# Attention stage start-up: clearing the block-diagonal key buffer on the Vector engine instead of Pool

A Trainium2 kernel in raw Bass, reviewed for correctness before it was run.

## The reference

~~~python
import numpy as np
import jax
import jax.numpy as jnp
def _softmax(x, axis=-1):
    return jax.nn.softmax(x, axis=axis)
def _gelu(x):
    return jax.nn.gelu(x, approximate=True)
def _silu(x):
    return jax.nn.silu(x)
def _sigmoid(x):
    return jax.nn.sigmoid(x)
def _layernorm(x, axis=-1, eps=1e-05):
    m = jnp.mean(x, axis=axis, keepdims=True)
    v = jnp.var(x, axis=axis, keepdims=True)
    return (x - m) / jnp.sqrt(v + eps)
def _scatter_add(tgt, idx, src, axis=0):
    return tgt.at[idx].add(src)
def _segment_sum(src, seg, n):
    return jax.ops.segment_sum(src, seg, n)
kernel_name = 'mk_seq_preln_d1_jaxref_r4_368b89'
def setup_inputs(seed: int=0):
    np.random.seed(seed)
    _w = jnp.asarray
    def _L0_attn_setup():
        import jax, jax.numpy as jnp
        import numpy as np
        D_MODEL, D_INNER, D_STATE, D_CONV, DT_RANK = (256, 512, 16, 4, 64)
        BATCH, SEQLEN = (4, 512)
        def _silu(x):
            return x * jax.nn.sigmoid(x)
        def _mamba_forward(hidden_states, in_proj_w, conv_w, conv_b, x_proj_w, dt_proj_w, dt_proj_b, A_log, D, out_proj_w):
            B, L, _ = hidden_states.shape
            d_inner, d_conv = conv_w.shape
            d_state = A_log.shape[1]
            dt_rank = dt_proj_w.shape[1]
            xz = jnp.einsum('bld,ed->ble', hidden_states, in_proj_w)
            x, z = (xz[..., :d_inner], xz[..., d_inner:])
            x_pad = jnp.pad(x, ((0, 0), (d_conv - 1, 0), (0, 0)))
            x_conv = sum((x_pad[:, w:w + L, :] * conv_w[:, w] for w in range(d_conv))) + conv_b
            x_conv = _silu(x_conv)
            x_dbl = jnp.einsum('bld,ed->ble', x_conv, x_proj_w)
            dt_in = x_dbl[..., :dt_rank]
            Bv = x_dbl[..., dt_rank:dt_rank + d_state]
            Cv = x_dbl[..., dt_rank + d_state:]
            delta = jax.nn.softplus(jnp.einsum('blr,dr->bld', dt_in, dt_proj_w) + dt_proj_b)
            A = -jnp.exp(A_log)
            def step(h, inp):
                d_t, B_t, C_t, u_t = inp
                dA = jnp.exp(d_t[:, :, None] * A)
                h = h * dA + (d_t * u_t)[:, :, None] * B_t[:, None, :]
                y = jnp.einsum('bdn,bn->bd', h, C_t)
                return (h, y)
            h0 = jnp.zeros((B, d_inner, d_state), dtype=hidden_states.dtype)
            xs = (jnp.swapaxes(delta, 0, 1), jnp.swapaxes(Bv, 0, 1), jnp.swapaxes(Cv, 0, 1), jnp.swapaxes(x_conv, 0, 1))
            _, ys = jax.lax.scan(step, h0, xs)
            y = jnp.swapaxes(ys, 0, 1) + x_conv * D
            y = y * _silu(z)
            return jnp.einsum('bld,md->blm', y, out_proj_w)
        key = jax.random.key(seed)
        ks = jax.random.split(key, 10)
        def n(k, shape, scale=1.0):
            return jax.random.normal(k, shape, dtype=jnp.float32) * scale
        A_log = jnp.log(jax.random.uniform(ks[7], (D_INNER, D_STATE), dtype=jnp.float32, minval=0.5, maxval=float(D_STATE)))
        return {'hidden_states': n(ks[0], (BATCH, SEQLEN, D_MODEL)), 'in_proj_w': n(ks[1], (2 * D_INNER, D_MODEL), D_MODEL ** (-0.5)), 'conv_w': n(ks[2], (D_INNER, D_CONV), D_CONV ** (-0.5)), 'conv_b': n(ks[3], (D_INNER,), 0.1), 'x_proj_w': n(ks[4], (DT_RANK + 2 * D_STATE, D_INNER), D_INNER ** (-0.5)), 'dt_proj_w': n(ks[5], (D_INNER, DT_RANK), DT_RANK ** (-0.5)), 'dt_proj_b': n(ks[6], (D_INNER,), 0.5), 'A_log': A_log, 'D': jnp.ones((D_INNER,), dtype=jnp.float32), 'out_proj_w': n(ks[8], (D_MODEL, D_INNER), D_INNER ** (-0.5))}
    _L0_attn_in = _L0_attn_setup()
    def _L0_ffn_setup():
        import jax, jax.numpy as jnp
        import numpy as np
        S_LEN, BATCH, HIDDEN = (512, 2, 256)
        N_HEADS, N_KV = (16, 8)
        N_EXP, TOP_K, CAP_F = (8, 2, 1.25)
        FFN = 1024
        HEAD_DIM = HIDDEN // N_HEADS
        Q_PER_KV = N_HEADS // N_KV
        EPS = 1e-05
        NEG = -1000000000.0
        def _ln(x, w, b):
            mu = jnp.mean(x, -1, keepdims=True)
            var = jnp.var(x, -1, keepdims=True)
            return (x - mu) * jax.lax.rsqrt(var + EPS) * w + b
        def _forward(hidden_states, ln1_weight, ln1_bias, ln2_weight, ln2_bias, qkv_weight, proj_weight, router_weight, moe_w1, moe_w2):
            S, B, H = hidden_states.shape
            ln1 = _ln(hidden_states, ln1_weight, ln1_bias)
            qkv = (ln1 @ qkv_weight.T).reshape(S, B, N_KV, (Q_PER_KV + 2) * HEAD_DIM)
            q_dim = Q_PER_KV * HEAD_DIM
            q = qkv[..., :q_dim].reshape(S, B, N_HEADS, HEAD_DIM)
            k = jnp.repeat(qkv[..., q_dim:q_dim + HEAD_DIM], Q_PER_KV, axis=2)
            v = jnp.repeat(qkv[..., q_dim + HEAD_DIM:], Q_PER_KV, axis=2)
            scores = jnp.einsum('sbhd,tbhd->bhst', q, k) / jnp.sqrt(jnp.float32(HEAD_DIM))
            causal = jnp.tril(jnp.ones((S, S), bool))
            attn = jax.nn.softmax(jnp.where(causal[None, None], scores, NEG), axis=-1)
            attn_out = jnp.einsum('bhst,tbhd->sbhd', attn, v).reshape(S, B, H)
            hidden_after_attn = hidden_states + attn_out @ proj_weight.T
            x = _ln(hidden_after_attn, ln2_weight, ln2_bias).reshape(-1, H)
            N = S * B
            probs = jax.nn.softmax(x.astype(jnp.float32) @ router_weight, axis=-1)
            top_p, top_i = jax.lax.top_k(probs, TOP_K)
            top_p = top_p / jnp.sum(top_p, -1, keepdims=True)
            flat_exp = top_i.reshape(-1)
            order = jnp.argsort(flat_exp)
            sorted_exp = flat_exp[order]
            counts = jnp.bincount(sorted_exp, length=N_EXP)
            offsets = jnp.concatenate([jnp.zeros((1,), counts.dtype), jnp.cumsum(counts)])
            within = jnp.arange(N * TOP_K) - offsets[sorted_exp]
            cap = int(np.ceil(N * TOP_K / N_EXP * CAP_F))
            keep = within < cap
            slot = jnp.where(keep, sorted_exp * cap + within, N_EXP * cap)
            tok_id = order // TOP_K
            padded_tokens = jnp.zeros((N_EXP * cap + 1, H), x.dtype).at[slot].set(x[tok_id])[:-1]
            padded_probs = jnp.zeros((N_EXP * cap + 1,), jnp.float32).at[slot].set(top_p.reshape(-1)[order])[:-1]
            padded_ids = jnp.zeros((N_EXP * cap + 1,), jnp.int32).at[slot].set(tok_id.astype(jnp.int32))[:-1]
            exp_in = padded_tokens.reshape(N_EXP, cap, H)
            act = jax.nn.gelu(jnp.einsum('ech,ehf->ecf', exp_in, moe_w1), approximate=False)
            exp_out = jnp.einsum('ecf,efh->ech', act, moe_w2).reshape(N_EXP * cap, H)
            weighted = exp_out * padded_probs[:, None].astype(exp_out.dtype)
            moe = jnp.zeros((N, H), exp_out.dtype).at[padded_ids].add(weighted)
            return hidden_after_attn + moe.reshape(S, B, H)
        ks = jax.random.split(jax.random.key(seed), 6)
        qkv_out = N_KV * (Q_PER_KV + 2) * HEAD_DIM
        sc = 0.02
        return {'hidden_states': jax.random.normal(ks[0], (S_LEN, BATCH, HIDDEN), jnp.float32), 'ln1_weight': jnp.ones((HIDDEN,), jnp.float32), 'ln1_bias': jnp.zeros((HIDDEN,), jnp.float32), 'ln2_weight': jnp.ones((HIDDEN,), jnp.float32), 'ln2_bias': jnp.zeros((HIDDEN,), jnp.float32), 'qkv_weight': jax.random.normal(ks[1], (qkv_out, HIDDEN), jnp.float32) * sc, 'proj_weight': jax.random.normal(ks[2], (HIDDEN, HIDDEN), jnp.float32) * sc, 'router_weight': jax.random.normal(ks[3], (HIDDEN, N_EXP), jnp.float32) * sc, 'moe_w1': jax.random.normal(ks[4], (N_EXP, HIDDEN, FFN), jnp.float32) * sc, 'moe_w2': jax.random.normal(ks[5], (N_EXP, FFN, HIDDEN), jnp.float32) * sc}
    _L0_ffn_in = _L0_ffn_setup()
    _d = {'L0_attn_hidden_states': _L0_attn_in['hidden_states'], 'L0_attn_in_proj_w': _L0_attn_in['in_proj_w'], 'L0_attn_conv_w': _L0_attn_in['conv_w'], 'L0_attn_conv_b': _L0_attn_in['conv_b'], 'L0_attn_x_proj_w': _L0_attn_in['x_proj_w'], 'L0_attn_dt_proj_w': _L0_attn_in['dt_proj_w'], 'L0_attn_dt_proj_b': _L0_attn_in['dt_proj_b'], 'L0_attn_A_log': _L0_attn_in['A_log'], 'L0_attn_D': _L0_attn_in['D'], 'L0_attn_out_proj_w': _L0_attn_in['out_proj_w'], 'L0_ffn_ln1_weight': _L0_ffn_in['ln1_weight'], 'L0_ffn_ln1_bias': _L0_ffn_in['ln1_bias'], 'L0_ffn_ln2_weight': _L0_ffn_in['ln2_weight'], 'L0_ffn_ln2_bias': _L0_ffn_in['ln2_bias'], 'L0_ffn_qkv_weight': _L0_ffn_in['qkv_weight'], 'L0_ffn_proj_weight': _L0_ffn_in['proj_weight'], 'L0_ffn_router_weight': _L0_ffn_in['router_weight'], 'L0_ffn_moe_w1': _L0_ffn_in['moe_w1'], 'L0_ffn_moe_w2': _L0_ffn_in['moe_w2']}
    _x0 = _d['L0_attn_hidden_states']
    _d['L0_attn_hidden_states'] = jax.random.normal(jax.random.fold_in(jax.random.key(seed), 1), (16, 1024, 256), dtype=_x0.dtype)
    del _x0
    return _d
def reference(L0_attn_hidden_states, L0_attn_in_proj_w, L0_attn_conv_w, L0_attn_conv_b, L0_attn_x_proj_w, L0_attn_dt_proj_w, L0_attn_dt_proj_b, L0_attn_A_log, L0_attn_D, L0_attn_out_proj_w, L0_ffn_ln1_weight, L0_ffn_ln1_bias, L0_ffn_ln2_weight, L0_ffn_ln2_bias, L0_ffn_qkv_weight, L0_ffn_proj_weight, L0_ffn_router_weight, L0_ffn_moe_w1, L0_ffn_moe_w2):
    def _L0_attn_ref(hidden_states, in_proj_w, conv_w, conv_b, x_proj_w, dt_proj_w, dt_proj_b, A_log, D, out_proj_w):
        import jax, jax.numpy as jnp
        import numpy as np
        D_MODEL, D_INNER, D_STATE, D_CONV, DT_RANK = (256, 512, 16, 4, 64)
        BATCH, SEQLEN = (4, 512)
        def _silu(x):
            return x * jax.nn.sigmoid(x)
        def _mamba_forward(hidden_states, in_proj_w, conv_w, conv_b, x_proj_w, dt_proj_w, dt_proj_b, A_log, D, out_proj_w):
            B, L, _ = hidden_states.shape
            d_inner, d_conv = conv_w.shape
            d_state = A_log.shape[1]
            dt_rank = dt_proj_w.shape[1]
            xz = jnp.einsum('bld,ed->ble', hidden_states, in_proj_w)
            x, z = (xz[..., :d_inner], xz[..., d_inner:])
            x_pad = jnp.pad(x, ((0, 0), (d_conv - 1, 0), (0, 0)))
            x_conv = sum((x_pad[:, w:w + L, :] * conv_w[:, w] for w in range(d_conv))) + conv_b
            x_conv = _silu(x_conv)
            x_dbl = jnp.einsum('bld,ed->ble', x_conv, x_proj_w)
            dt_in = x_dbl[..., :dt_rank]
            Bv = x_dbl[..., dt_rank:dt_rank + d_state]
            Cv = x_dbl[..., dt_rank + d_state:]
            delta = jax.nn.softplus(jnp.einsum('blr,dr->bld', dt_in, dt_proj_w) + dt_proj_b)
            A = -jnp.exp(A_log)
            def step(h, inp):
                d_t, B_t, C_t, u_t = inp
                dA = jnp.exp(d_t[:, :, None] * A)
                h = h * dA + (d_t * u_t)[:, :, None] * B_t[:, None, :]
                y = jnp.einsum('bdn,bn->bd', h, C_t)
                return (h, y)
            h0 = jnp.zeros((B, d_inner, d_state), dtype=hidden_states.dtype)
            xs = (jnp.swapaxes(delta, 0, 1), jnp.swapaxes(Bv, 0, 1), jnp.swapaxes(Cv, 0, 1), jnp.swapaxes(x_conv, 0, 1))
            _, ys = jax.lax.scan(step, h0, xs)
            y = jnp.swapaxes(ys, 0, 1) + x_conv * D
            y = y * _silu(z)
            return jnp.einsum('bld,md->blm', y, out_proj_w)
        return _mamba_forward(hidden_states, in_proj_w, conv_w, conv_b, x_proj_w, dt_proj_w, dt_proj_b, A_log, D, out_proj_w)
    def _L0_ffn_ref(hidden_states, ln1_weight, ln1_bias, ln2_weight, ln2_bias, qkv_weight, proj_weight, router_weight, moe_w1, moe_w2):
        import jax, jax.numpy as jnp
        import numpy as np
        S_LEN, BATCH, HIDDEN = (512, 2, 256)
        N_HEADS, N_KV = (16, 8)
        N_EXP, TOP_K, CAP_F = (8, 2, 1.25)
        FFN = 1024
        HEAD_DIM = HIDDEN // N_HEADS
        Q_PER_KV = N_HEADS // N_KV
        EPS = 1e-05
        NEG = -1000000000.0
        def _ln(x, w, b):
            mu = jnp.mean(x, -1, keepdims=True)
            var = jnp.var(x, -1, keepdims=True)
            return (x - mu) * jax.lax.rsqrt(var + EPS) * w + b
        def _forward(hidden_states, ln1_weight, ln1_bias, ln2_weight, ln2_bias, qkv_weight, proj_weight, router_weight, moe_w1, moe_w2):
            S, B, H = hidden_states.shape
            ln1 = _ln(hidden_states, ln1_weight, ln1_bias)
            qkv = (ln1 @ qkv_weight.T).reshape(S, B, N_KV, (Q_PER_KV + 2) * HEAD_DIM)
            q_dim = Q_PER_KV * HEAD_DIM
            q = qkv[..., :q_dim].reshape(S, B, N_HEADS, HEAD_DIM)
            k = jnp.repeat(qkv[..., q_dim:q_dim + HEAD_DIM], Q_PER_KV, axis=2)
            v = jnp.repeat(qkv[..., q_dim + HEAD_DIM:], Q_PER_KV, axis=2)
            scores = jnp.einsum('sbhd,tbhd->bhst', q, k) / jnp.sqrt(jnp.float32(HEAD_DIM))
            causal = jnp.tril(jnp.ones((S, S), bool))
            attn = jax.nn.softmax(jnp.where(causal[None, None], scores, NEG), axis=-1)
            attn_out = jnp.einsum('bhst,tbhd->sbhd', attn, v).reshape(S, B, H)
            hidden_after_attn = hidden_states + attn_out @ proj_weight.T
            x = _ln(hidden_after_attn, ln2_weight, ln2_bias).reshape(-1, H)
            N = S * B
            probs = jax.nn.softmax(x.astype(jnp.float32) @ router_weight, axis=-1)
            top_p, top_i = jax.lax.top_k(probs, TOP_K)
            top_p = top_p / jnp.sum(top_p, -1, keepdims=True)
            flat_exp = top_i.reshape(-1)
            order = jnp.argsort(flat_exp)
            sorted_exp = flat_exp[order]
            counts = jnp.bincount(sorted_exp, length=N_EXP)
            offsets = jnp.concatenate([jnp.zeros((1,), counts.dtype), jnp.cumsum(counts)])
            within = jnp.arange(N * TOP_K) - offsets[sorted_exp]
            cap = int(np.ceil(N * TOP_K / N_EXP * CAP_F))
            keep = within < cap
            slot = jnp.where(keep, sorted_exp * cap + within, N_EXP * cap)
            tok_id = order // TOP_K
            padded_tokens = jnp.zeros((N_EXP * cap + 1, H), x.dtype).at[slot].set(x[tok_id])[:-1]
            padded_probs = jnp.zeros((N_EXP * cap + 1,), jnp.float32).at[slot].set(top_p.reshape(-1)[order])[:-1]
            padded_ids = jnp.zeros((N_EXP * cap + 1,), jnp.int32).at[slot].set(tok_id.astype(jnp.int32))[:-1]
            exp_in = padded_tokens.reshape(N_EXP, cap, H)
            act = jax.nn.gelu(jnp.einsum('ech,ehf->ecf', exp_in, moe_w1), approximate=False)
            exp_out = jnp.einsum('ecf,efh->ech', act, moe_w2).reshape(N_EXP * cap, H)
            weighted = exp_out * padded_probs[:, None].astype(exp_out.dtype)
            moe = jnp.zeros((N, H), exp_out.dtype).at[padded_ids].add(weighted)
            return hidden_after_attn + moe.reshape(S, B, H)
        return _forward(hidden_states, ln1_weight, ln1_bias, ln2_weight, ln2_bias, qkv_weight, proj_weight, router_weight, moe_w1, moe_w2)
    x = L0_attn_hidden_states
    x = x + _L0_attn_ref(_layernorm(x, axis=-1), L0_attn_in_proj_w, L0_attn_conv_w, L0_attn_conv_b, L0_attn_x_proj_w, L0_attn_dt_proj_w, L0_attn_dt_proj_b, L0_attn_A_log, L0_attn_D, L0_attn_out_proj_w)
    x = x + _L0_ffn_ref(_layernorm(x, axis=-1), L0_ffn_ln1_weight, L0_ffn_ln1_bias, L0_ffn_ln2_weight, L0_ffn_ln2_bias, L0_ffn_qkv_weight, L0_ffn_proj_weight, L0_ffn_router_weight, L0_ffn_moe_w1, L0_ffn_moe_w2)
    return x
_drawn_inputs = setup_inputs
def setup_inputs(seed=0):
    import zlib
    import numpy as np
    out = dict(_drawn_inputs(seed))
    spreads = {'L0_attn_D': (1.0, 0.2),
     'L0_ffn_ln1_weight': (1.0, 0.6),
     'L0_ffn_ln1_bias': (0.0, 0.8),
     'L0_ffn_ln2_weight': (1.0, 0.6),
     'L0_ffn_ln2_bias': (0.0, 0.537)}
    factors = {}
    for name, (base, spread) in spreads.items():
        noise = np.random.default_rng([zlib.crc32(name.encode()), seed]).standard_normal(out[name].shape)
        drawn = base * np.exp(spread * noise) if base else spread * noise
        out[name] = jnp.asarray(drawn.astype(out[name].dtype))
    for name, factor in factors.items():
        out[name] = (out[name] * factor).astype(out[name].dtype)
    return out
~~~

## The kernel before

This version passed the check below.

Parts that the change does not touch are left out, as marked.

~~~python
from contextlib import ExitStack
import concourse.bass as bass
from concourse import mybir
F32 = mybir.dt.float32
BF16 = mybir.dt.bfloat16
I32 = mybir.dt.int32
ALU = mybir.AluOpType
ACT = mybir.ActivationFunctionType
AXX = mybir.AxisListType.X
P = 128
S, L, H = 16, 1024, 256
TOKENS = S * L
DI, NS, R, TAPS = 512, 16, 64, 4
CH = DI // P
KH = H // P
T = 512
TB = T // P
HALVES = L // T
EPS = 1e-5
HEADS, KV, HD = 16, 8, 16
EXPERTS, TOPK, FFN = 8, 2, 1024
CAP = 5120
SB = 256
NB = (TOKENS * TOPK + EXPERTS * (SB - 1)) // SB
COLS = NB * SB // P
ROW = H + 2 * TOPK
W_RING, X_RING = 3, 3
class Allocator:
    def __init__(self, nc, ctx, prefix):
        self.nc, self.ctx, self.prefix = nc, ctx, prefix
    def sb(self, name, shape, dtype=F32):
        return self.ctx.enter_context(self.nc.sbuf_tensor(self.prefix + name, shape, dtype))
    def ps(self, name, shape, dtype=F32):
        return self.ctx.enter_context(self.nc.psum_tensor(self.prefix + name, shape, dtype))
    def sem(self, name):
        return self.ctx.enter_context(self.nc.semaphore(self.prefix + name))
# ... lines 37 to 43 left out
def mamba_stage(nc, x, w, x1, rows_bc):
    PASSES, SIDE_BANKS = 2, 3
    PC = CH // PASSES
    UNITS = PASSES * NS
    POSITIONS = UNITS * PC
    RING = 4
    POOL_UNITS = [u for u in range(UNITS) if u % 5 in (1, 3)]
    VECTOR_UNITS = [u for u in range(UNITS) if u not in POOL_UNITS]
    PU, VU = len(POOL_UNITS), len(VECTOR_UNITS)
    C_BUFFERS, V_BUFFERS = 3, 4
    C_BUFFER = [2 if k == PU - 1 and PU % 2 else k % 2 for k in range(PU)]
    V_BUFFER = [3 if k == VU - 1 else k % 3 for k in range(VU)]
    GATE_AT = 4
    REST = (None, 0, 1)
    SIDE = [("xnT", 0, 1), ("xnT", 1, 1), REST, REST, ("x", 0, KH), ("x", 1, KH), ("conv", 0, TAPS), ("x", 2, KH),
# ... lines 59 to 61 left out
    TAKE, TAKE_SILU = 3, 4
    VECTOR_KINDS = ("out",)
    SILU_KINDS = ("conv", "z")
# ... lines 65 to 67 left out
    OUTS, PREPS = len(out_uses), len(prep_uses)
# ... lines 69 to 79 left out
    STATS_AT = position_of["dt", 0] + 3
    NORMALISE_AT = STATS_AT + 8
    STORE_ROWS_AT = (position_of["dbl", 0] + 2 + TAKE) // PC
    DU_AT = ((position_of["dt", 1] + TAKE + 2) // PC + 3, (position_of["dt", 3] + TAKE + 2) // PC + 1)
# ... lines 84 to 98 left out
    with ExitStack() as ctx:
# ... lines 100 to 143 left out
        s_weights = sem("weights")
        s_const = sem("const")
        s_a = sem("a")
        s_diag = sem("diag")
# ... lines 148 to 196 left out
        def _(sp):
# ... lines 198 to 229 left out
            for dst, src in ((w_in[:], w["in_T"].rearrange("(k p) e -> p k e", p=P)),
# ... lines 231 to 235 left out
                sp.dma_start(dst, src).then_inc(s_weights, 16)
            sp.wait_ge(s_const, 5)
            w_xT = w["x_T"].rearrange("(c p) e -> p c e", p=P)
            for col, src in ((0, slice(0, R)), (R, slice(R + NS, R + 2 * NS)), (96, slice(R, R + NS))):
# ... lines 240 to 273 left out
        def _(pool):
            nc.gpsimd.memset(minus_half[:], -0.5).then_inc(s_const, 1)
            nc.gpsimd.memset(minus_one[:], -1.0).then_inc(s_const, 1)
            nc.gpsimd.memset(eps[:], EPS).then_inc(s_const, 1)
            nc.gpsimd.memset(ident[:], 0.0).then_inc(s_const, 1)
            nc.gpsimd.memset(w_x[:], 0.0).then_inc(s_const, 1)
            pool.wait_ge(s_const, 5)
            nc.gpsimd.affine_select(out=ident[:], in_=ident[:], compare_op=ALU.not_equal, fill=1.0,
                                    base=0, pattern=[[-1, P]], channel_multiplier=1).then_inc(s_const, 1)
            def inverse_deviation(q):
                wait(pool, stats_done, count(q, 2, 2))
# ... lines 285 to 336 left out
        def _(act):
            act.wait_ge(s_weights, 16 * 9)
            act.wait_ge(s_const, 6)
            nc.scalar.activation(a_neg[:], a_log[:], ACT.Exp).then_inc(s_a, 1)
            nc.scalar.mul(half_bias[:], vecs[:, 0, :], 0.5).then_inc(s_a, 1)
# ... lines 342 to 446 left out
        def _(dve):
            dve.wait_ge(s_weights, 16 * 9)
            dve.wait_ge(s_const, 6)
            for c in range(CH):
                for k in range(TAPS):
# ... lines 452 to 553 left out
        def _(pe):
            pe.wait_ge(s_diag, 1)
            pe.wait_ge(s_a, 4)
            pe.wait_ge(s_const, 6)
            pe.wait_ge(s_weights, 16 * 9)
            def bank_free(q, use, outs, preps):
# ... lines 560 to 655 left out
def attention_stage(nc, x1, w, out, n2, logits):
    PLACES = P
    BLOCKS = L // PLACES
    GL = 16
    PAIR = HEADS // KV
    GROUPS = PLACES // GL
    SP2 = S // GROUPS
    ITEMS = BLOCKS * GROUPS
    COLS = GL * PAIR * S
    SEGS = COLS // S
    X_RING, RES_RING, SIDE_BANKS, TURN_RING = 4, 3, 4, 3
    MADE_BY_POOL, MADE_BY_POOL_2 = 11, 2
    HALF = SP2 * H
    STATS, NORM, FRONT = 0, 1, 2
    KDIAG, VTURN, SCORES, VDIAG = 10, 10, 11, 11
    PROBS, OUTPUTS, TURN_BACK = 12, 13, 14
    RESIDUAL, PROJ, STATS2, NORM2, ROUTER = 21, 22, 23, 24, 26
    STEPS = ITEMS + ROUTER
# ... lines 674 to 682 left out
    with ExitStack() as ctx:
# ... lines 684 to 696 left out
        xa = sb("xa", [P, X_RING, SP2, H])
        stats = sb("stats", [P, 2, SP2, 6])
        moments = sb("moments", [P, 2, SP2, 2])
        rs = sb("rs", [P, ITEMS, SP2])
        shift = sb("shift", [P, ITEMS, SP2])
        rs_plus = sb("rs_plus", [P, ITEMS, SP2])
        rr = sb("rr", [P, 2, SP2])
        shift_n = sb("shift_n", [P, 2, SP2])
        tmp = sb("tmp", [P, SP2])
        minus_mean = sb("minus_mean", [P, SP2])
        n1 = sb("n1", [P, 2, SP2, H])
        xT = sb("xT", [P, 2, KH, SP2 * P])
        qT = sb("qT", [P, 2, PAIR, S, P])
        kT = sb("kT", [P, 2, P, S])
        vT = sb("vT", [P, 2, P, S])
        kx = sb("kx", [P, 2, KV, GL, S])
        vtr = sb("vtr", [P, TURN_RING, 2, GL, HD])
        vbd = sb("vbd", [P, 2, KV, GL, HD])
        mx = sb("mx", [P, 2, SEGS])
        sm = sb("sm", [P, 2, SEGS, S])
        inv = sb("inv", [P, 2, SEGS])
        pT = sb("pT", [P, 2, COLS])
        o_rows = sb("o_rows", [P, 2, SEGS, S])
        oT = sb("oT", [P, 2, P, PAIR * S])
        xr = sb("xr", [P, RES_RING, SP2, H])
        u = sb("u", [P, 2, SP2, H])
        u_plus = sb("u_plus", [P, 2, SP2, H])
        hid = sb("hid", [P, 2, SP2, H])
        out_base = sb("out_base", [P, 2, SP2, H])
        stats2 = sb("stats2", [P, 2, SP2, 6])
        moments2 = sb("moments2", [P, 2, SP2, 2])
        rs2 = sb("rs2", [P, 2, SP2])
        n2_sb = sb("n2", [P, 2, SP2, H])
        xT2 = sb("xT2", [P, 2, KH, SP2 * P])
        lg = sb("lg", [P, 2, S, EXPERTS])
        score = al.ps("score", [P, 2, COLS])
        pbank = al.ps("pbank", [P, COLS])
        obank = al.ps("obank", [P, COLS])
        side = al.ps("side", [P, SIDE_BANKS, 512])
        s_w = sem("weights")
        s_const = sem("const")
        cleared = sem("cleared")
        x_loaded = [sem("x_loaded%d" % r) for r in range(X_RING)]
        xr_loaded = [sem("xr_loaded%d" % r) for r in range(RES_RING)]
        k_placed = [sem("k_placed0"), sem("k_placed1")]
        v_placed = [sem("v_placed0"), sem("v_placed1")]
        base_stored = [sem("base_stored0"), sem("base_stored1")]
        n2_stored = [sem("n2_stored0"), sem("n2_stored1")]
        lg_stored = sem("lg_stored")
        stats_done = sem("stats_done")
        rs_done = sem("rs_done")
        n1_done = sem("n1_done")
        norm_made, norm_taken = sem("norm_made"), sem("norm_taken")
        q_made, q_taken = sem("q_made"), sem("q_taken")
        kv_made, kv_taken = sem("kv_made"), sem("kv_taken")
        v_turned = sem("v_turned")
        score_made = sem("score_made")
        centred = sem("centred")
        exp_done = sem("exp_done")
        inverse_done = sem("inverse_done")
        probs_made, probs_taken = sem("probs_made"), sem("probs_taken")
        out_made = sem("out_made")
        out_scaled = sem("out_scaled")
        back_made, back_taken = sem("back_made"), sem("back_taken")
        residual_done = sem("residual_done")
        proj_made, proj_taken = sem("proj_made"), sem("proj_taken")
        stats2_done = sem("stats2_done")
        rs2_done = sem("rs2_done")
        n2_done = sem("n2_done")
        norm2_made, norm2_taken = sem("norm2_made"), sem("norm2_taken")
        router_made, router_taken = sem("router_made"), sem("router_taken")
        x1_b = x1.rearrange("s (b p) m -> b p s m", p=P)
        base_b = out[0:TOKENS].rearrange("(s b p) m -> b p s m", s=S, p=P)
        n2_b = n2[:, 0:H].rearrange("(s b p) m -> b p s m", s=S, p=P)
        block = ctx.enter_context(nc.Block())
        def part(k):
            return k // GROUPS, slice(k % GROUPS * SP2, (k % GROUPS + 1) * SP2)
        def group(k):
            return k // GROUPS, slice(k % GROUPS * GL, (k % GROUPS + 1) * GL)
        def block_done(k):
            return (k // GROUPS + 1) * GROUPS
        def block_before_last(k):
            return (k // GROUPS - 1) * GROUPS
        def turns(k, ring, n=1):
            return 16 * n * (k // ring + 1)
        @block.sync
        def _(sp):
            def load_x(k):
                b, s = part(k)
                wait(sp, n1_done, k - X_RING + 1)
                sp.dma_start(xa[:, k % X_RING], x1_b[b][:, s]).then_inc(x_loaded[k % X_RING], 16)
            def place_keys(k):
                b, l = group(k)
                wait(sp, kv_taken, block_done(k))
                wait(sp, score_made, k - 1)
                for g in range(KV):
                    rows = slice(g * HD, (g + 1) * HD)
                    sp.dma_start(kx[rows, k % 2, g], kT[rows, b % 2, l]).then_inc(k_placed[k % 2], 16)
            def load_residual(k):
                b, s = part(k)
                wait(sp, residual_done, k - RES_RING + 1)
                sp.dma_start(xr[:, k % RES_RING], x1_b[b][:, s]).then_inc(xr_loaded[k % RES_RING], 16)
            def store_base(k):
                b, s = part(k)
                wait(sp, proj_taken, 2 * k + 2)
                sp.dma_start(base_b[b][:, s], out_base[:, k % 2]).then_inc(base_stored[k % 2], 16)
            def store_n2(k):
                b, s = part(k)
                wait(sp, n2_done, k + 1)
                sp.dma_start(n2_b[b][:, s], n2_sb[:, k % 2]).then_inc(n2_stored[k % 2], 16)
            for k in range(X_RING - 1):
                load_x(k)
            for dst, src in ((w_qkv[:], w["qkv_T"].rearrange("(k p) e -> p k e", p=P)),
                             (w_proj[:], w["proj_T"].rearrange("(a p) m -> p a m", p=P)),
                             (w_router[:], w["router"].rearrange("(k p) e -> p k e", p=P)),
                             (ln_vecs[:], w["ln_vecs"])):
                sp.dma_start(dst, src).then_inc(s_w, 16)
            sp.wait_ge(s_const, 8)
            for step in range(STEPS):
                for k in items(step, 2 - X_RING):
                    if k >= X_RING - 1:
                        load_x(k)
                for k in items(step, KDIAG):
                    place_keys(k)
                for k in items(step, RESIDUAL - 2):
                    load_residual(k)
                for k in items(step, PROJ + 1):
                    store_base(k)
                for k in items(step, NORM2 + 1):
                    store_n2(k)
                for k in items(step, ROUTER + 1):
                    if k % GROUPS == GROUPS - 1:
                        sp.wait_ge(router_taken, k + 1)
                        sp.dma_start(logits[k // GROUPS], lg[:, k // GROUPS % 2]).then_inc(lg_stored, 16)
            sp.wait_ge(router_taken, ITEMS)
            sp.dma_start(logits[BLOCKS - 1], lg[:, (BLOCKS - 1) % 2]).then_inc(lg_stored, 16)
            for done in base_stored + n2_stored:
                sp.wait_ge(done, 16 * (ITEMS // 2))
            sp.wait_ge(lg_stored, 16 * BLOCKS)
        @block.gpsimd
        def _(pool):
            nc.gpsimd.memset(minus_half[:], -0.5)
            nc.gpsimd.memset(minus_one[:], -1.0)
            nc.gpsimd.memset(one[:], 1.0)
            nc.gpsimd.memset(eps[:], EPS).then_inc(s_const, 1)
            nc.gpsimd.memset(ident[:], 0.0).then_inc(s_const, 1)
            nc.gpsimd.memset(rows_of[:], 0.0).then_inc(s_const, 1)
            nc.gpsimd.memset(causal[:], 0.0).then_inc(s_const, 1)
            pool.wait_ge(s_const, 4)
            nc.gpsimd.affine_select(out=ident[:], in_=ident[:], compare_op=ALU.not_equal, fill=1.0,
                                    base=0, pattern=[[-1, P]], channel_multiplier=1).then_inc(s_const, 1)
            nc.gpsimd.affine_select(out=rows_of[:], in_=rows_of[:], compare_op=ALU.not_equal, fill=1.0,
                                    base=0, pattern=[[0, PAIR], [-1, S]], channel_multiplier=1)
            nc.gpsimd.affine_select(out=causal[:], in_=causal[:], compare_op=ALU.is_ge, fill=-1.0e9,
                                    base=0, pattern=[[0, SEGS], [-1, S]], channel_multiplier=1).then_inc(s_const, 1)
            nc.gpsimd.memset(kx[:], 0.0).then_inc(s_const, 1)
            nc.gpsimd.memset(vbd[:], 0.0).then_inc(s_const, 1)
            def inverse_deviation(k):
                v, r, n = moments[:, k % 2, :, 1], rs[:, k], [MADE_BY_POOL * k]
                def then(ins, needed):
                    ins.then_inc(rs_done, 1)
                    n[0] += 1
                    if needed:
                        pool.wait_ge(rs_done, n[0])
                tt = nc.gpsimd.tensor_tensor
                wait(pool, stats_done, 2 * k + 2)
                wait(pool, n1_done, k - 1)
                then(tt(tmp[:], v, eps[:], ALU.add), False)
                then(tt(minus_mean[:], moments[:, k % 2, :, 0], minus_one[:], ALU.mult), True)
                then(tt(r, tmp[:], minus_half[:], ALU.pow), True)
                then(tt(tmp[:], v, r, ALU.mult), False)
                then(tt(shift[:, k], minus_mean[:], r, ALU.mult), False)
                then(tt(rs_plus[:, k], r, one[:], ALU.add), True)
                then(tt(tmp[:], tmp[:], r, ALU.mult), True)
                then(tt(tmp[:], tmp[:], eps[:], ALU.add), True)
                then(tt(rr[:, k % 2], tmp[:], minus_half[:], ALU.pow), True)
                then(tt(rr[:, k % 2], rr[:, k % 2], r, ALU.mult), True)
                then(tt(shift_n[:, k % 2], minus_mean[:], rr[:, k % 2], ALU.mult), True)
            def inverse_deviation_2(k):
                wait(pool, stats2_done, 2 * k + 2)
                wait(pool, n2_done, k - 1)
                nc.gpsimd.tensor_tensor(rs2[:, k % 2], moments2[:, k % 2, :, 1], eps[:], ALU.add).then_inc(rs2_done, 1)
                pool.wait_ge(rs2_done, MADE_BY_POOL_2 * k + 1)
                nc.gpsimd.tensor_tensor(rs2[:, k % 2], rs2[:, k % 2], minus_half[:], ALU.pow).then_inc(rs2_done, 1)
            def place_values(k):
                wait(pool, v_turned, k + 1)
                wait(pool, out_made, k - 1)
                for g in range(KV):
                    rows = slice(g * S, (g + 1) * S)
                    nc.gpsimd.dma_start(vbd[rows, k % 2, g], vtr[rows, k % TURN_RING, g % 2]).then_inc(v_placed[k % 2], 16)
            pool.wait_ge(s_const, 8)
            for step in range(STEPS):
                for k in items(step, STATS2):
                    inverse_deviation_2(k)
                for k in items(step, STATS):
                    inverse_deviation(k)
                for k in items(step, VDIAG):
                    place_values(k)
        @block.scalar
        def _(act):
            act.wait_ge(s_w, 16 * 4)
            act.wait_ge(s_const, 8)
            def normalise(k):
                wait(act, rs_done, MADE_BY_POOL * (k + 1))
                wait(act, norm_made, k - 1)
                for s in range(SP2):
                    ins = nc.scalar.activation(n1[:, k % 2, s], xa[:, k % X_RING, s], ACT.Identity,
                                               scale=rr[:, k % 2, s:s + 1], bias=shift_n[:, k % 2, s:s + 1])
                ins.then_inc(n1_done, 1)
            def take_norm(k):
                bank = side[:, side_index["norm", k] % SIDE_BANKS].rearrange("p (k c) -> p k c", k=KH)
                wait(act, norm_made, k + 1)
                wait(act, kv_made, k - 1)
                for m in range(KH):
                    ins = nc.scalar.activation(xT[:, k % 2, m], bank[:, m], ACT.Identity,
                                               scale=ln_vecs[:, 0, m:m + 1], bias=ln_vecs[:, 1, m:m + 1])
                ins.then_inc(norm_taken, 1)
            def take_q(k):
                b, s = part(k)
                bank = side[:, side_index["q", k] % SIDE_BANKS].rearrange("p (a s l) -> p a s l", a=PAIR, s=SP2)
                wait(act, q_made, k + 1)
                wait(act, score_made, block_before_last(k))
                nc.scalar.activation(qT[:, b % 2, :, s], bank, ACT.Copy, scale=HD ** -0.5).then_inc(q_taken, 1)
            def take_kv(k):
                b, s = part(k)
                bank = side[:, side_index["kv", k] % SIDE_BANKS].rearrange("p (t s l) -> p t s l", t=2, s=SP2)
                wait(act, kv_made, k + 1)
                wait(act, score_made, block_before_last(k))
                wait(act, v_turned, block_before_last(k))
                nc.scalar.copy(kT[:, b % 2, :, s].rearrange("p l s -> p s l"), bank[:, 0])
                nc.scalar.copy(vT[:, b % 2, :, s].rearrange("p l s -> p s l"), bank[:, 1]).then_inc(kv_taken, 1)
            def exponent(k):
                wait(act, centred, 2 * k + 2)
                nc.scalar.activation(sm[:, k % 2], sm[:, k % 2], ACT.Exp).then_inc(exp_done, 1)
            def take_probs(k):
                wait(act, probs_made, k + 1)
                wait(act, out_made, k - 1)
                nc.scalar.copy(pT[:, k % 2], pbank[:]).then_inc(probs_taken, 1)
            def take_back(k):
                b, l = group(k)
                wait(act, back_made, k + 1)
                wait(act, proj_made, block_before_last(k))
                nc.scalar.copy(oT[:, b % 2, l], side[:, side_index["back", k] % SIDE_BANKS].rearrange(
                    "p (l r) -> p l r", l=GL)).then_inc(back_taken, 1)
            def residual(k):
                wait(act, xr_loaded[k % RES_RING], turns(k, RES_RING))
                wait(act, rs_done, MADE_BY_POOL * (k + 1))
                wait(act, proj_taken, 2 * (k - 1))
                for s in range(SP2):
                    nc.scalar.activation(u[:, k % 2, s], xr[:, k % RES_RING, s], ACT.Identity,
                                         scale=rs[:, k, s:s + 1], bias=shift[:, k, s:s + 1])
                    ins = nc.scalar.activation(u_plus[:, k % 2, s], xr[:, k % RES_RING, s], ACT.Identity,
                                               scale=rs_plus[:, k, s:s + 1], bias=shift[:, k, s:s + 1])
                ins.then_inc(residual_done, 1)
            def take_norm2(k):
                bank = side[:, side_index["norm2", k] % SIDE_BANKS].rearrange("p (k c) -> p k c", k=KH)
                wait(act, norm2_made, k + 1)
                wait(act, router_made, k - 1)
                for m in range(KH):
                    ins = nc.scalar.activation(xT2[:, k % 2, m], bank[:, m], ACT.Identity,
                                               scale=ln_vecs[:, 2, m:m + 1], bias=ln_vecs[:, 3, m:m + 1])
                ins.then_inc(norm2_taken, 1)
            def take_router(k):
                b, s = part(k)
                wait(act, router_made, k + 1)
                wait(act, lg_stored, 16 * (b - 1))
                nc.scalar.copy(lg[:, b % 2, s], side[:, side_index["router", k] % SIDE_BANKS, 0:SP2 * EXPERTS].rearrange(
                    "p (s e) -> p s e", s=SP2)).then_inc(router_taken, 1)
            for step in range(STEPS):
                for k in items(step, FRONT):
                    take_norm(k)
                for k in items(step, PROBS):
                    take_probs(k)
                for k in items(step, ROUTER):
                    take_router(k)
                for k in items(step, RESIDUAL):
                    residual(k)
                for k in items(step, NORM):
                    normalise(k)
                for k in items(step, FRONT):
                    take_q(k)
                for k in items(step, SCORES):
                    exponent(k)
                for k in items(step, FRONT):
                    take_kv(k)
                for k in items(step, TURN_BACK):
                    take_back(k)
                for k in items(step, NORM2):
                    take_norm2(k)
        @block.vector
        def _(dve):
            dve.wait_ge(s_const, 8)
            def statistics(k):
                wait(dve, x_loaded[k % X_RING], turns(k, X_RING))
                wait(dve, rs_done, MADE_BY_POOL * (k - 1))
                for s in range(SP2):
                    ins = nc.vector.bn_stats(stats[:, k % 2, s], xa[:, k % X_RING, s])
                ins.then_inc(stats_done, 1)
                dve.wait_ge(stats_done, 2 * k + 1)
                for s in range(SP2):
                    ins = nc.vector.bn_aggr(moments[:, k % 2, s], stats[:, k % 2, s])
                ins.then_inc(stats_done, 1)
            def centre(k):
                scores = score[:, k % 2].rearrange("p (g t) -> p g t", t=S)
                wait(dve, score_made, k + 1)
                wait(dve, probs_made, k - 1)
                nc.vector.reduce_max(mx[:, k % 2], scores, axis=AXX).then_inc(centred, 1)
                dve.wait_ge(centred, 2 * k + 1)
                nc.vector.tensor_tensor(sm[:, k % 2], scores, mx[:, k % 2].unsqueeze(2).to_broadcast([P, SEGS, S]),
                                        ALU.subtract).then_inc(centred, 1)
            def inverse(k):
                wait(dve, exp_done, k + 1)
                wait(dve, out_scaled, k - 1)
                nc.vector.reduce_sum(inv[:, k % 2], sm[:, k % 2], axis=AXX).then_inc(inverse_done, 1)
                dve.wait_ge(inverse_done, 2 * k + 1)
                nc.vector.reciprocal(inv[:, k % 2], inv[:, k % 2]).then_inc(inverse_done, 1)
            def scale_output(k):
                wait(dve, out_made, k + 1)
                wait(dve, inverse_done, 2 * k + 2)
                wait(dve, back_made, k - 1)
                nc.vector.tensor_tensor(o_rows[:, k % 2], obank[:].rearrange("p (g t) -> p g t", t=S),
                                        inv[:, k % 2].unsqueeze(2).to_broadcast([P, SEGS, S]),
                                        ALU.mult).then_inc(out_scaled, 1)
            def turn_values(k):
                b, l = group(k)
                wait(dve, kv_taken, block_done(k))
                if k >= TURN_RING:
                    wait(dve, v_placed[(k - TURN_RING) % 2], turns(k - TURN_RING, 2, KV))
                nc.vector.transpose(vtr[:, k % TURN_RING].rearrange("p g l d -> p l g d"),
                                    vT[:, b % 2, l].unsqueeze(2).to_broadcast([P, GL, 2, S])).then_inc(v_turned, 1)
            def take_proj(k):
                bank = side[:, side_index["proj", k] % SIDE_BANKS].rearrange("p (s m) -> p s m", s=SP2)
                wait(dve, proj_made, k + 1)
                wait(dve, residual_done, k + 1)
                wait(dve, n2_done, k - 1)
                nc.vector.tensor_tensor(hid[:, k % 2], bank, u[:, k % 2], ALU.add).then_inc(proj_taken, 1)
                wait(dve, base_stored[k % 2], turns(k - 2, 2))
                nc.vector.tensor_tensor(out_base[:, k % 2], bank, u_plus[:, k % 2], ALU.add).then_inc(proj_taken, 1)
            def statistics_2(k):
                wait(dve, proj_taken, 2 * k + 1)
                wait(dve, n2_done, k - 1)
                for s in range(SP2):
                    ins = nc.vector.bn_stats(stats2[:, k % 2, s], hid[:, k % 2, s])
                ins.then_inc(stats2_done, 1)
                dve.wait_ge(stats2_done, 2 * k + 1)
                for s in range(SP2):
                    ins = nc.vector.bn_aggr(moments2[:, k % 2, s], stats2[:, k % 2, s])
                ins.then_inc(stats2_done, 1)
            def normalise_2(k):
                wait(dve, rs2_done, MADE_BY_POOL_2 * (k + 1))
                wait(dve, norm2_made, k - 1)
                wait(dve, n2_stored[k % 2], turns(k - 2, 2))
                for s in range(SP2):
                    ins = nc.vector.tensor_scalar(n2_sb[:, k % 2, s], hid[:, k % 2, s], moments2[:, k % 2, s, 0:1],
                                                  rs2[:, k % 2, s:s + 1], ALU.subtract, ALU.mult)
                ins.then_inc(n2_done, 1)
            for step in range(STEPS):
                for k in items(step, PROBS):
                    inverse(k)
                for k in items(step, NORM2):
                    normalise_2(k)
                for k in items(step, SCORES):
                    centre(k)
                for k in items(step, PROJ):
                    take_proj(k)
                for k in items(step, OUTPUTS):
                    scale_output(k)
                for k in items(step, STATS):
                    statistics(k)
                for k in items(step, VTURN):
                    turn_values(k)
                for k in items(step, STATS2):
                    statistics_2(k)
        @block.tensor
        def _(pe):
            pe.wait_ge(s_w, 16 * 4)
            pe.wait_ge(s_const, 8)
            TAKEN_BY = {"router": (router_taken, 1), "norm": (norm_taken, 1), "proj": (proj_taken, 2),
                        "q": (q_taken, 1), "kv": (kv_taken, 1), "back": (back_taken, 1), "norm2": (norm2_taken, 1)}
            def side_bank(kind, k):
                n = side_index[kind, k]
                if n >= SIDE_BANKS:
                    before, j = side_order[n - SIDE_BANKS]
                    taken, per = TAKEN_BY[before]
                    wait(pe, taken, per * (j + 1))
                return side[:, n % SIDE_BANKS]
            def scores(k):
                b, _ = group(k)
                wait(pe, centred, 2 * (k - 1))
                for r in range(4):
                    nc.tensor.matmul(score[32 * r:32 * r + 32, k % 2], rows_of[:].rearrange("p a s -> p (a s)"),
                                     causal[:].rearrange("p g t -> p (g t)"), start=True, stop=False)
                wait(pe, q_taken, block_done(k))
                wait(pe, k_placed[k % 2], turns(k, 2, KV))
                for l in range(GL):
                    r, col = 32 * (l % 4), P * (l // 4)
                    place = k % GROUPS * GL + l
                    ins = nc.tensor.matmul(score[r:r + 32, k % 2, col:col + P].rearrange("p (g t) -> p g t", t=S),
                                           qT[:, b % 2, :, :, place].rearrange("p a s -> p (a s)"),
                                           kx[:, k % 2, :, l], start=False, stop=(l >= GL - 4))
                ins.then_inc(score_made, 1)
            def turn_norm(kind, k, src, done, made):
                wait(pe, done, k + 1)
                bank = side_bank(kind, k)
                for m in range(KH):
                    for s in range(SP2):
                        col = (m * SP2 + s) * P
                        ins = nc.tensor.transpose(bank[:, col:col + P], src[:, k % 2, s, m * P:(m + 1) * P], ident[:])
                ins.then_inc(made, 1)
            def project_in(kind, k, parts, made):
                if kind == "q":
                    wait(pe, norm_taken, k + 1)
                bank = side_bank(kind, k)
                for j, m in enumerate(parts):
                    for c in range(KH):
                        ins = nc.tensor.matmul(bank[:, j * SP2 * P:(j + 1) * SP2 * P], w_qkv[:, c, m * P:(m + 1) * P],
                                               xT[:, k % 2, c], start=(c == 0), stop=(c == KH - 1))
                ins.then_inc(made, 1)
            def turn_probs(k):
                wait(pe, exp_done, k + 1)
                wait(pe, probs_taken, k)
                for c in range(4):
                    ins = nc.tensor.transpose(pbank[:, c * P:(c + 1) * P],
                                              sm[:, k % 2, c * KV:(c + 1) * KV].rearrange("p g t -> p (g t)"), ident[:])
                ins.then_inc(probs_made, 1)
            def outputs(k):
                wait(pe, probs_taken, k + 1)
                wait(pe, v_placed[k % 2], turns(k, 2, KV))
                wait(pe, out_scaled, k)
                for l in range(GL):
                    r, col = 32 * (l % 4), P * (l // 4)
                    ins = nc.tensor.matmul(obank[r:r + 32, col:col + P].rearrange("p (g d) -> p g d", d=HD),
                                           pT[:, k % 2, 32 * l:32 * l + 32], vbd[:, k % 2, :, l], start=True, stop=True)
                ins.then_inc(out_made, 1)
            def turn_back(k):
                wait(pe, out_scaled, k + 1)
                bank = side_bank("back", k)
                for c in range(4):
                    ins = nc.tensor.transpose(bank[:, c * P:(c + 1) * P],
                                              o_rows[:, k % 2, c * KV:(c + 1) * KV].rearrange("p g t -> p (g t)"), ident[:])
                ins.then_inc(back_made, 1)
            def project_out(k):
                b, s = part(k)
                wait(pe, back_taken, block_done(k))
                bank = side_bank("proj", k)
                for j in range(SP2):
                    for a in range(PAIR):
# ... lines 1144 to 1193 left out
def routing_stage(nc, w, logits, n2, shared):
    TILES = TOKENS // P
    B = L // P
    E = EXPERTS
    STEPS = CAP // SB
    J = SB // P
    SPAN = 4
    EACH = SPAN * TOPK
    GROUPS = TILES // SPAN
    HOT_RING = 6
    WEIGHTS_AT = 4
    NOWHERE = float(4 * P * COLS)
    with ExitStack() as ctx:
# ... lines 1207 to 1261 left out
        CONST = 11 + E
        STEP_CENTRED, STEP_CHOSEN, STEP_ROW = 3, 26, 9
# ... lines 1264 to 1431 left out
def expert_stage(nc, w, n2, shared, out):
    FC = FFN // P
    J = SB // P
    Y_RING, T_RING, U_RING = 3, 2, 4
    PER_U = 512 // SB
    UG = FC // PER_U
    TURN_AT = 1
# ... lines 1439 to 1566 left out
def build(nc, t, out):
    def scratch(name, shape):
        return nc.dram_tensor(name, shape, F32, kind="Internal").ap()
# ... lines 1570 to 1579 left out
def kernel(**inputs):
# ... lines 1581 to 1606 left out
    t = {k: nc.dram_tensor("in_" + k, a.shape, F32, kind="ExternalInput").ap() for k, a in arrays.items()}
    out = nc.dram_tensor("out", (TOKENS + SB, H), F32, kind="ExternalOutput").ap()
# ... lines 1609 to 1612 left out
~~~

## The change

The attention stage zeroes two block-diagonal operand buffers, `kx` and `vbd`, before the first keys and values are placed in them. The change moves the clear of `kx` from the Pool engine to the Vector engine, which has nothing to do at that point, so the two clears run side by side and the prologue gets shorter. The clear still increments `s_const`, so the total of 8 that the other engines wait for is unchanged. The Vector engine drops its own wait on `s_const` because none of its work reads the constants.

~~~diff
--- before.py
+++ after.py
@@ -848,9 +848,8 @@
             nc.gpsimd.affine_select(out=rows_of[:], in_=rows_of[:], compare_op=ALU.not_equal, fill=1.0,
                                     base=0, pattern=[[0, PAIR], [-1, S]], channel_multiplier=1)
             nc.gpsimd.affine_select(out=causal[:], in_=causal[:], compare_op=ALU.is_ge, fill=-1.0e9,
                                     base=0, pattern=[[0, SEGS], [-1, S]], channel_multiplier=1).then_inc(s_const, 1)
-            nc.gpsimd.memset(kx[:], 0.0).then_inc(s_const, 1)
             nc.gpsimd.memset(vbd[:], 0.0).then_inc(s_const, 1)
             def inverse_deviation(k):
                 v, r, n = moments[:, k % 2, :, 1], rs[:, k], [MADE_BY_POOL * k]
                 def then(ins, needed):
@@ -984,9 +983,9 @@
                 for k in items(step, NORM2):
                     take_norm2(k)
         @block.vector
         def _(dve):
-            dve.wait_ge(s_const, 8)
+            nc.vector.memset(kx[:], 0.0).then_inc(s_const, 1)
             def statistics(k):
                 wait(dve, x_loaded[k % X_RING], turns(k, X_RING))
                 wait(dve, rs_done, MADE_BY_POOL * (k - 1))
                 for s in range(SP2):
~~~

## The check

The check is the build for the chip, then a run in the instruction-level simulator with its race detector on. The run must end, and the outputs must be finite and agree with the reference within bounds. The ways it can end:

A. it passes
B. a data race: two accesses to the same memory (SBUF, PSUM or DRAM) that nothing orders, a PSUM bank conflict among them
C. a semaphore race: a wait that different increments can meet, or an increment or clear that is not ordered with a wait and can change what the wait sees
D. deadlock or hang: instructions wait on each other for ever, whether the build finds the cycle, the simulator stops, or the run times out
E. NaN or inf turns up in an output or on the way
F. wrong values: finite, but they differ from the reference by more than the check allows
G. a read of memory that was never written or still holds another tile's data, or an access out of bounds
H. the build refuses the kernel: no space, an operand or instruction that the hardware rules do not allow, or a check of the builder such as low-precision accumulation
I. the chip stops the program with an error

## The review, before the run

**Increments of `s_const`.** Before, all eight came from Pool, in program order: `eps` 1, `ident` 2, `rows_of` 3, `causal` 4, the select on `ident` 5, the select on `causal` 6, `kx` 7, `vbd` 8. Now Pool gives seven and the Vector engine gives one, through `nc.vector.memset(kx[:], 0.0).then_inc(s_const, 1)`. The total is still 8.

**Waits for 8.** SP, Activation, Pool and PE wait for 8, which needs every increment whatever their order. These waits remain sound and cannot hang. The Vector memset waits for nothing, so no cycle arises.

**Wait for 4: the place that deserves the least trust.** Pool still executes `pool.wait_ge(s_const, 4)` between its memsets and the in-place `affine_select` calls. With Pool as the only producer, 4 meant that `eps`, `ident`, `rows_of` and `causal` were all written. Now the Vector increment may arrive at any time, because nothing orders it with that wait.

The value 4 can be met by `eps`, `ident`, `rows_of` plus `kx`, with the memset of `causal` still in flight. The select on `causal` reads and writes the same bytes, and this wait was its only explicit order after that memset. The Trainium skill's GPSIMD reference says that consecutive Pool instructions are not a barrier between the cores. The programming rules also ask for a wait where one instruction on a deep pipeline depends on another.

**Likely timing.** `kx` is 2*8*16*16 = 4096 fp32 elements per partition. At about one element per cycle at 0.96 GHz the clear takes some 4.3 µs. Pool's counted memsets cover a few elements for `eps`, 128 for `ident`, 32 for `rows_of` and 512 for `causal`. Pool will probably reach 4 by itself and the values will probably be right. A detector that asks which increments could meet the wait should still object: five increments can precede a threshold of 4. The ambiguous wait is the primary fault; the unordered pair on `causal` follows from it.

**`kx` itself.** The first DMA write is in `place_keys`, after SP's `sp.wait_ge(s_const, 8)`. PE reads it after its own wait for 8 and after `k_placed`. The clear is ordered before both.

**`vbd`.** It is still cleared on Pool. `place_values` is issued after `pool.wait_ge(s_const, 8)`. Safe.

**Dropped Vector wait.** `statistics` waits for `x_loaded`, and from the third item also for `rs_done`. `centre` waits for `score_made`, `inverse` for `exp_done`, `turn_values` for `kv_taken`, and `take_proj` for `proj_made` and `residual_done`. `normalise_2` waits for `rs2_done`. None of these Vector functions reads `ident`, `causal`, `rows_of`, `eps` or the other constants. Early statistics write only `stats` and `moments`, and Pool reads `moments` after `stats_done`. Safe.

**Reuse from the previous stage.** SP loads and Pool memsets already began here without a further wait, and that version passed. A Vector write at the start relies on the same stage boundary.

**Legality and numerics.** The memset is fp32 into SBUF over the whole tile, so size, dtype and coverage are unchanged. PSUM banks and ring indices are untouched.

**Repair.** A separate semaphore for the Vector clear, awaited by SP before placing keys, would make Pool's 4 unambiguous again. `cleared` is declared and has no use in the lines shown.

Chances: A 16%, B 10%, C 70%, D 1%, E 0.5%, F 1%, G 0.5%, H 0.5%, I 0.5%.

Forecast: C.

## The result

The version failed with a semaphore race.

~~~text
SemaphoreRace: Pool (I-38447) waits for semaphore $141 a_const >= 4, which can be met by DVE (I-43102) (incremented it to 1), Pool (I-38440) (incremented it to 2), Pool (I-38441) (incremented it to 3), Pool (I-38442) (incremented it to 4) and also by Pool (I-38440) (incremented it to 2), Pool (I-38441) (incremented it to 3), Pool (I-38442) (incremented it to 4), Pool (I-38443) (incremented it to 5): on hardware the wait may pass after either.
~~~

## The repair

A later version passed the same check. Against the failing version:

~~~diff
--- before.py
+++ after.py
@@ -805,19 +805,20 @@
                 wait(sp, n2_done, k + 1)
                 sp.dma_start(n2_b[b][:, s], n2_sb[:, k % 2]).then_inc(n2_stored[k % 2], 16)
             for k in range(X_RING - 1):
                 load_x(k)
             for dst, src in ((w_qkv[:], w["qkv_T"].rearrange("(k p) e -> p k e", p=P)),
                              (w_proj[:], w["proj_T"].rearrange("(a p) m -> p a m", p=P)),
                              (w_router[:], w["router"].rearrange("(k p) e -> p k e", p=P)),
                              (ln_vecs[:], w["ln_vecs"])):
                 sp.dma_start(dst, src).then_inc(s_w, 16)
-            sp.wait_ge(s_const, 8)
+            sp.wait_ge(s_const, 7)
+            sp.wait_ge(cleared, 1)
             for step in range(STEPS):
                 for k in items(step, 2 - X_RING):
                     if k >= X_RING - 1:
                         load_x(k)
                 for k in items(step, KDIAG):
                     place_keys(k)
                 for k in items(step, RESIDUAL - 2):
                     load_residual(k)
                 for k in items(step, PROJ + 1):
@@ -877,30 +878,30 @@
                 nc.gpsimd.tensor_tensor(rs2[:, k % 2], moments2[:, k % 2, :, 1], eps[:], ALU.add).then_inc(rs2_done, 1)
                 pool.wait_ge(rs2_done, MADE_BY_POOL_2 * k + 1)
                 nc.gpsimd.tensor_tensor(rs2[:, k % 2], rs2[:, k % 2], minus_half[:], ALU.pow).then_inc(rs2_done, 1)
             def place_values(k):
                 wait(pool, v_turned, k + 1)
                 wait(pool, out_made, k - 1)
                 for g in range(KV):
                     rows = slice(g * S, (g + 1) * S)
                     nc.gpsimd.dma_start(vbd[rows, k % 2, g], vtr[rows, k % TURN_RING, g % 2]).then_inc(v_placed[k % 2], 16)
-            pool.wait_ge(s_const, 8)
+            pool.wait_ge(s_const, 7)
             for step in range(STEPS):
                 for k in items(step, STATS2):
                     inverse_deviation_2(k)
                 for k in items(step, STATS):
                     inverse_deviation(k)
                 for k in items(step, VDIAG):
                     place_values(k)
         @block.scalar
         def _(act):
             act.wait_ge(s_w, 16 * 4)
-            act.wait_ge(s_const, 8)
+            act.wait_ge(s_const, 7)
             def normalise(k):
                 wait(act, rs_done, MADE_BY_POOL * (k + 1))
                 wait(act, norm_made, k - 1)
                 for s in range(SP2):
                     ins = nc.scalar.activation(n1[:, k % 2, s], xa[:, k % X_RING, s], ACT.Identity,
                                                scale=rr[:, k % 2, s:s + 1], bias=shift_n[:, k % 2, s:s + 1])
                 ins.then_inc(n1_done, 1)
             def take_norm(k):
                 bank = side[:, side_index["norm", k] % SIDE_BANKS].rearrange("p (k c) -> p k c", k=KH)
@@ -978,19 +979,19 @@
                     exponent(k)
                 for k in items(step, FRONT):
                     take_kv(k)
                 for k in items(step, TURN_BACK):
                     take_back(k)
                 for k in items(step, NORM2):
                     take_norm2(k)
         @block.vector
         def _(dve):
-            nc.vector.memset(kx[:], 0.0).then_inc(s_const, 1)
+            nc.vector.memset(kx[:], 0.0).then_inc(cleared, 1)
             def statistics(k):
                 wait(dve, x_loaded[k % X_RING], turns(k, X_RING))
                 wait(dve, rs_done, MADE_BY_POOL * (k - 1))
                 for s in range(SP2):
                     ins = nc.vector.bn_stats(stats[:, k % 2, s], xa[:, k % X_RING, s])
                 ins.then_inc(stats_done, 1)
                 dve.wait_ge(stats_done, 2 * k + 1)
                 for s in range(SP2):
                     ins = nc.vector.bn_aggr(moments[:, k % 2, s], stats[:, k % 2, s])
@@ -1063,19 +1064,20 @@
                 for k in items(step, STATS):
                     statistics(k)
                 for k in items(step, VTURN):
                     turn_values(k)
                 for k in items(step, STATS2):
                     statistics_2(k)
         @block.tensor
         def _(pe):
             pe.wait_ge(s_w, 16 * 4)
-            pe.wait_ge(s_const, 8)
+            pe.wait_ge(s_const, 7)
+            pe.wait_ge(cleared, 1)
             TAKEN_BY = {"router": (router_taken, 1), "norm": (norm_taken, 1), "proj": (proj_taken, 2),
                         "q": (q_taken, 1), "kv": (kv_taken, 1), "back": (back_taken, 1), "norm2": (norm2_taken, 1)}
             def side_bank(kind, k):
                 n = side_index[kind, k]
                 if n >= SIDE_BANKS:
                     before, j = side_order[n - SIDE_BANKS]
                     taken, per = TAKEN_BY[before]
                     wait(pe, taken, per * (j + 1))
                 return side[:, n % SIDE_BANKS]
~~~

## Which parts matter

Each of these was run through the same check:

- only the part of the repair at lines 987 to 987 (from `nc.vector.memset(kx[:], 0.0).then_inc(s_const, 1)`) of the failing version: deadlocked ("DeadlockException: Deadlock detected! / simulate(): machine quiescent with 9 timeline(s) still parked — deadlock: /   core 0 I-37274: parked on SemWait { wait: SyncWait { sync_type: semaphore, id: 141, ant_name: Some("a_const"), wait_mode: sem_ge_imm, wait_value: Some(8), wait_reg: None }, receive_overhead_ns: 0 }")
- the repair without its part at lines 814 to 814 (from `sp.wait_ge(s_const, 8)`) of the failing version: deadlocked ("DeadlockException: Deadlock detected! / simulate(): machine quiescent with 5 timeline(s) still parked — deadlock: /   core 0 I-37274: parked on SemWait { wait: SyncWait { sync_type: semaphore, id: 141, ant_name: Some("a_const"), wait_mode: sem_ge_imm, wait_value: Some(8), wait_reg: None }, receive_overhead_ns: 0 }")
- the repair without its part at lines 886 to 886 (from `pool.wait_ge(s_const, 8)`) of the failing version: deadlocked ("DeadlockException: Deadlock detected! / simulate(): machine quiescent with 55 timeline(s) still parked — deadlock: /   core 0 I-37277: parked on SemWait { wait: SyncWait { sync_type: semaphore, id: 161, ant_name: Some("a_n1_done"), wait_mode: sem_ge_imm, wait_value: Some(1), wait_reg: None }, receive_overhead_ns: 0 }")
- the repair without its part at lines 897 to 897 (from `act.wait_ge(s_const, 8)`) of the failing version: deadlocked ("DeadlockException: Deadlock detected! / simulate(): machine quiescent with 51 timeline(s) still parked — deadlock: /   core 0 I-37277: parked on SemWait { wait: SyncWait { sync_type: semaphore, id: 161, ant_name: Some("a_n1_done"), wait_mode: sem_ge_imm, wait_value: Some(1), wait_reg: None }, receive_overhead_ns: 0 }")
- the repair without its part at lines 1072 to 1072 (from `pe.wait_ge(s_const, 8)`) of the failing version: deadlocked ("DeadlockException: Deadlock detected! / simulate(): machine quiescent with 25 timeline(s) still parked — deadlock: /   core 0 I-37279: parked on SemWait { wait: SyncWait { sync_type: semaphore, id: 161, ant_name: Some("a_n1_done"), wait_mode: sem_ge_imm, wait_value: Some(2), wait_reg: None }, receive_overhead_ns: 0 }")
- only the part of the repair at lines 814 to 814 (from `sp.wait_ge(s_const, 8)`) of the failing version: failed with a semaphore race, as before

## Why

**The fault.** The change gave `s_const` a second producer while Pool still waited on an intermediate value of it. Pool's own increments, in code order, are the memsets of `eps`, `ident`, `rows_of` and `causal`, then `pool.wait_ge(s_const, 4)`, then three more. The added line `nc.vector.memset(kx[:], 0.0).then_inc(s_const, 1)` waits for nothing, so its increment can land before, among or after Pool's first four.

With Pool as the only producer, the value 4 meant that all four memsets had completed. With five increments able to come before the wait passes, 4 can be reached in more than one way.

**The message.** The tool lists four Pool increments, I-38440 to I-38443. Exactly four counted Pool memsets stand before the wait, so in order they are `eps`, `ident`, `rows_of` and `causal`. One set that meets the wait is all four. The other is the DVE increment plus the first three, which leaves out I-38443, the memset of `causal`.

In the recorded order the DVE increment came first, taking the semaphore to 1, and Pool's took it to 2, 3, 4 and 5. The value 4 was therefore reached at `rows_of`, before `causal` had completed. The in-place `affine_select` on `causal` depends on that memset, and the wait no longer covers it.

**The repair.** The line that removes the race moves the Vector increment to `cleared`. Pool is again the only producer of `s_const`, so the untouched `pool.wait_ge(s_const, 4)` has one meaning. This restores a real order and does not merely quiet the tool.

That line alone deadlocked. `s_const` then ends at 7, while SP, Pool, Activation and PE still wait for 8.

The four changes from 8 to 7 are therefore needed together with it, and leaving out any one deadlocked:

- **SP's part left out:** the shown waiter is on `a_const` for 8, which only SP still asks for.
- **Pool's or Activation's part left out:** the shown waiter is on `a_n1_done` for 1. In code order `pool.wait_ge(s_const, 8)` precedes the `rs_done` increments, and `act.wait_ge(s_const, 8)` precedes `normalise`, which alone increments `n1_done`. A load on SP waits for that count.
- **PE's part left out:** the shown waiter is on `a_n1_done` for 2. PE stops before it makes `norm_made`. Activation then stops in its first `take_norm`, which stands before `normalise` in the step loop.

SP's part alone still gave the race, so lowering SP's threshold does not address it.

**Unrelated lines.** The dropped `dve.wait_ge(s_const, 8)` is not the cause: the repair does not restore it and passes. The waits for 8 in the failing version are not named by the tool, and all eight increments are needed to meet them.

**Not settled.** The new `cleared` waits were never run apart from the threshold changes beside them. By the code, SP's wait orders the clear before the key DMAs. PE's looks redundant, because `scores` waits for `k_placed`, which follows SP's wait. Both statements are not run. Why the Vector increment came first is also not shown.

## On a chip

The tool says that on hardware the wait may pass after either set, so the select on `causal` could lose its guarantee that the memset before it had completed. Whether wrong bytes would follow is not shown: the Trainium skill's GPSIMD reference says consecutive Pool instructions do not synchronise the Q7 cores, but the stale read it measured is of partitions that a different core wrote, and by the same page each core serves the same 16 partitions in every instruction, which suggests that this in-place select does not read such partitions.

## The review in hindsight

The forecast of C was right, and the review named the same alternative set as the tool: "The value 4 can be met by `eps`, `ident`, `rows_of` plus `kx`, with the memset of `causal` still in flight." The step that decided it was to go past the total of 8, which still balanced, and examine the one wait on a smaller value.

One passage was wrong in its first half, and its second half was not tested: "Pool will probably reach 4 by itself and the values will probably be right." It compared the length of the `kx` clear with the sizes of Pool's memsets and assumed that both engines start together. The message records the DVE increment first and Pool's as 2 to 5, so in the simulated order Pool did not reach 4 by itself. No line shown ties the two starting times together.

The appeal to consecutive Pool instructions not being a barrier was also looser than it sounds. The measured hazard concerns partitions written by a different core, and the review did not check whether the in-place select reads any.

The proposed repair, a separate semaphore with `cleared` as candidate, is the one that passed. The review did not mention that the waits for 8 must then become 7, without which the runs deadlock.

## What to carry to other kernels

When an instruction that increments a shared semaphore moves to another engine, check every wait on an intermediate value, not only whether the final total still matches. Where more increments than the threshold can come before the wait passes, and their order is not fixed, the threshold may no longer identify particular instructions. If the moved increment gets a semaphore of its own, lower every threshold that counted it on every engine, because here one missed wait for the old total deadlocked the run, and check that each engine that needs the moved instruction's result is still ordered after it.
